# A change to a kernel

A Trainium2 kernel in raw Bass. Each change is traced through the code before it is run; then its result is given, and at the end why.

## The inputs

From the reference program:

~~~python
kernel_name = 'mk_flamingo_gated_d1_seqx_r4_0bcec6'
~~~

The reference program's inputs, by name, type and shape:

~~~text
x: float32 [2, 512, 1024]
ctx_4096: float32 [2, 1024, 1024]
g_xattn: float32 [1]
g_ffn: float32 [1]
L0_xattn_x1_scale: float32 [1]
L0_xattn_x1_zp: float32 [1]
L0_xattn_x2_scale: float32 [1]
L0_xattn_x2_zp: float32 [1]
L0_ffn_W_base: float32 [1024, 1024]
L0_ffn_b_base: float32 [1024]
L0_ffn_W_gate: float32 [8, 1024]
L0_ffn_W_thr: float32 [1024]
L0_ffn_b_thr: float32 [1]
L0_ffn_A_w: float32 [8, 16, 1024]
L0_ffn_B_w: float32 [8, 1024, 16]
~~~

## The kernel

This version passes the check below. Parts that the changes do not touch are left out, as marked.

~~~python
from contextlib import ExitStack
import concourse.bass as bass
from concourse import mybir
F32 = mybir.dt.float32
F32R = mybir.dt.float32r
BF16 = mybir.dt.bfloat16
ALU = mybir.AluOpType
ACT = mybir.ActivationFunctionType
AX = mybir.AxisListType
P = 128
ROUND = 12582912.0
QMAX = 255.0
# ... lines 13 to 16 left out
def gated_block(nc, x, ctx_in, g_x, g_f, x1_scale, x1_zp, x2_scale, x2_zp,
                W_base, b_base, W_gate, W_thr, b_thr, A_w, B_w, out):
    B, S, D = x.shape
    O = W_base.shape[0]
    E, R, _ = A_w.shape
    assert E * R == P and O == D
    KT = D // P
    MT = S // P
    T = B * MT
    H = 512
    NH = D // H
    KH = KT // NH
    CPH = KT // 2
    CPB = NH * CPH
    G = P + E + 1
    GP = G + G % 2
# ... lines 33 to 58 stand in the diff
        def sb(name, shape, dt=F32):
            return es.enter_context(nc.sbuf_tensor(name, shape, dt))
        def sem(name):
            return es.enter_context(nc.semaphore(name))
        xs = sb("xs", [P, T, D])
        q2 = sb("q2", [P, KT, D], BF16)
        ring = sb("ring", [P, NS, 2 * H])
        work = sb("work", [P, NW, D])
        q1 = sb("q1", [P, 2, D], BF16)
        q1T = sb("q1T", [P, KT, S], BF16)
        WTh = sb("WTh", [P, KT, WC], F32R)
        WTl = sb("WTl", [P, KT, WC], F32R)
        BTh = sb("BTh", [P, O], F32R)
        BTl = sb("BTl", [P, O], F32R)
        lnTh = sb("lnTh", [P, 2, D], F32R)
        lnTl = sb("lnTl", [P, 2, D], F32R)
# ... lines 75 to 77 left out
        colbc = sb("colbc", [P, D])
        tb = sb("tb", [P, O])
# ... lines 80 to 88 left out
        rt = sb("rt", [P, T])
        gt = sb("gt", [P, 2, 64])
        bank = [es.enter_context(nc.psum_tensor(f"bank{i}", [P, H], F32)) for i in range(8)]
        S1, Z1, S2, Z2, GX, GF, BT_ = [prm[:, i:i + 1] for i in range(7)]
        (R1, R2, TGX, TGF, SS, CA, D1, D1C, RROW, BROW, NBT, Z1D, D2) = [con[:, i:i + 1] for i in range(13)]
        s_scales = sem("s_scales")
        s_param = sem("s_param")
        s_recip = sem("s_recip")
        s_bias = sem("s_bias")
        x_loaded = [sem(f"x_loaded{t}") for t in range(T)]
        slot_loaded = [sem(f"slot_loaded{s}") for s in range(NS)]
        s_ident = sem("s_ident")
        pool_step = sem("pool_step")
        dve_step = sem("dve_step")
        act_step = sem("act_step")
        s_tanh = sem("s_tanh")
        s_const = sem("s_const")
        moments = [sem("ln1_moments"), sem("ln2_moments")]
        coefs = [sem("ln1_coefs"), sem("ln2_coefs")]
        q1_affine = sem("q1_affine")
        q1_ready = sem("q1_ready")
        ctx_affine = sem("ctx_affine")
        q2_ready = sem("q2_ready")
# ... lines 112 to 117 stand in the diff
        row_added = sem("row_added")
        ln_ready = sem("ln_ready")
        g_ready = sem("g_ready")
        max_ready = sem("max_ready")
        exp_ready = sem("exp_ready")
        hw_ready = sem("hw_ready")
        b_regrouped = sem("b_regrouped")
# ... lines 125 to 131 stand in the diff
        s_stored = sem("s_stored")
        block = es.enter_context(nc.Block())
        def source(key):
            kind, n = key
            dst = ring[:, slot_of[key], :]
            if kind == "ctx":
                b, h, k2 = n // CPB, n % CPB // CPH, n % CPH
                src = ctx_in[b, 2 * k2 * P:2 * (k2 + 1) * P, h * H:(h + 1) * H].rearrange("(k p) n -> p k n", p=P)
                return dst.rearrange("p (k n) -> p k n", k=2), src
            if kind == "A":
                return dst, A_w.rearrange("e r d -> (e r) d")
            if kind == "W":
                return dst, W_base[n * P:(n + 1) * P, :]
            if kind == "B":
                return (dst.rearrange("p (e c) -> p e c", e=E),
                        B_w.rearrange("e (p j) r -> p e (j r)", p=P))
        @block.sync
        def _(sp):
            def load_x(t):
                b, m = t // MT, t % MT
                sp.dma_start(xs[:, t, :], x[b, m * P:(m + 1) * P, :]).then_inc(x_loaded[t], 16)
            def load(n):
                key = chunks[n]
                if n >= NS:
                    old = chunks[n - NS]
                    if old[0] == "ctx":
                        sp.wait_ge(q2_ready, old[1] + 1)
                    elif old[0] == "B":
                        sp.wait_ge(b_regrouped, 1)
                    else:
                        last = (old[0], old[1], 0 if old[0] == "gates" else 1)
                        sp.wait_ge(flipped, flip_no[last] + 1)
                s = slot_of[key]
                if key[0] == "gates":
                    sp.dma_start(ring[0:E, s, :], W_gate).then_inc(slot_loaded[s], 16)
                    sp.dma_start(ring[E:E + 1, s, :], W_thr.rearrange("(a d) -> a d", a=1)).then_inc(gates_loaded, 16)
                else:
                    dst, src = source(key)
                    sp.dma_start(dst, src).then_inc(slot_loaded[s], 16)
            for t in range(MT):
                load_x(t)
            n_first = len(chunks) - CPB
            for n in range(n_first):
                if n == CPB:
                    sp.dma_start(tb[:, :], b_base.rearrange("(a d) -> a d", a=1).to_broadcast([P, O])).then_inc(s_bias, 16)
                load(n)
            for t in range(MT, T):
                load_x(t)
            for n in range(n_first, len(chunks)):
# ... lines 181 to 194 stand in the diff
                return src[:, :], lnTh[:, j, cols], lnTl[:, j, cols]
            if kind == "B":
                v = [t_[:, :].rearrange("k (p j) -> k j p", j=8)[:, 4 * i:4 * i + 4, :] for t_ in (BTh, BTl)]
                return src[:, :].rearrange("k (j p) -> k j p", j=4), v[0], v[1]
            if kind == "gates":
                s = src[:, 0:KT * 16].rearrange("p (k c) -> p k c", k=KT)[:, :, 0:E + 1]
                return s, WTh[:, :, P:G], WTl[:, :, P:G]
            c0 = 0 if kind == "A" else GP + n * P
# ... lines 203 to 209 stand in the diff
            def link(ins):
                n_step[0] += 1
                ins.then_inc(pool_step, 1)
                pool.wait_ge(pool_step, n_step[0])
            link(nc.gpsimd.memset(idf[:, :], 0.0))
            link(nc.gpsimd.affine_select(out=idf[:, :], in_=idf[:, :], compare_op=ALU.not_equal, fill=1.0,
                                         base=0, pattern=[[-1, P]], channel_multiplier=1))
            nc.gpsimd.tensor_copy(idb[:, :], idf[:, :]).then_inc(s_ident, 1)
            nc.gpsimd.memset(ones_b[:, :], 1.0).then_inc(s_ident, 1)
            link(nc.gpsimd.memset(mhalf[:, :], -0.5))
            if GP > G:
                nc.gpsimd.memset(WTh[:, :, G:GP].bitcast(F32), 0.0).then_inc(s_ident, 1)
                nc.gpsimd.memset(WTl[:, :, G:GP].bitcast(F32), 0.0).then_inc(s_ident, 1)
            def ln_coefs(i, t):
                pool.wait_ge(moments[i], t + 1)
                mean, var = mv[:, i, t, 0:1], mv[:, i, t, 1:2]
                ve, y, c, scale, bias = [cf[:, i, t, n:n + 1] for n in range(5)]
                link(nc.gpsimd.tensor_scalar(ve, var, EPS, None, ALU.add))
                link(nc.gpsimd.tensor_tensor(scale if i else y, ve, mhalf[:, :], ALU.pow))
                if i == 0:
                    link(nc.gpsimd.tensor_tensor(scale, y, R1, ALU.mult))
                    link(nc.gpsimd.tensor_tensor(c, mean, scale, ALU.mult))
                    nc.gpsimd.tensor_tensor(bias, Z1, c, ALU.subtract).then_inc(coefs[i], 1)
# ... lines 233 to 277 stand in the diff
                    kind, t = works[n - NW]
                    if kind == "q":
                        act.wait_ge(q1_ready, t + 1)
                    else:
                        act.wait_ge(flipped, flip_no["ln", t, 1] + 1)
                return work[:, n % NW, :]
            def affine_q1(t):
                w = work_free(("q", t))
                act.wait_ge(coefs[0], t + 1)
                nc.scalar.activation(w, xs[:, t, :], ACT.Identity, bias=cf[:, 0, t, 4:5],
                                     scale=cf[:, 0, t, 3:4]).then_inc(q1_affine, 1)
            def affine_ctx(c):
# ... lines 290 to 306 stand in the diff
                w = work_free(("n", t))
                act.wait_ge(coefs[1], t + 1)
                nc.scalar.activation(w, xs[:, t, :], ACT.Identity, bias=cf[:, 1, t, 4:5],
                                     scale=cf[:, 1, t, 3:4]).then_inc(ln_ready, 1)
            def gate_exps(t):
                j = t % 2
                g = bank[3 * j]
                act.wait_ge(g_ready, t + 1)
                act.wait_ge(max_ready, t + 1)
                nc.scalar.activation(gt[:, j, 2:3], g[:, G - 1:G], ACT.Exp, bias=NBT, scale=-1.0).then_inc(exp_ready, 1)
                nc.scalar.activation(gt[:, j, 8:8 + E], g[:, P:P + E], ACT.Exp, bias=gt[:, j, 1:2],
                                     accum_out=gt[:, j, 4:5]).then_inc(exp_ready, 1)
            def hw_split_hi(t):
# ... lines 320 to 366 stand in the diff
            def link(ins):
                n_step[0] += 1
                ins.then_inc(dve_step, 1)
                dve.wait_ge(dve_step, n_step[0])
            def ln_moments(i, t):
                if i == 0:
                    dve.wait_ge(x_loaded[t], 16)
                for h in range(NH):
                    if i == 1:
                        b, m = t // MT, t % MT
                        dve.wait_ge(x1_ready, (b * NH + h) * MT + m + 1)
                    ins = nc.vector.bn_stats(st[:, i, t, h, :], xs[:, t, h * H:(h + 1) * H])
                    ins.then_inc(dve_step, 1)
                    n_step[0] += 1
                dve.wait_ge(dve_step, n_step[0])
                nc.vector.bn_aggr(mv[:, i, t, :], st[:, i, t, :, :].rearrange("p a b -> p (a b)")).then_inc(moments[i], 1)
            def round_q1(t):
                dve.wait_ge(q1_affine, t + 1)
                w = work[:, work_no["q", t] % NW, :]
                link(nc.vector.tensor_scalar(w, w, QMAX, 0.0, ALU.min, ALU.max))
                if t >= 2:
# ... lines 388 to 403 stand in the diff
                s = ring[:, slot_of["ctx", c], :]
                link(nc.vector.tensor_scalar(s, s, QMAX, 0.0, ALU.min, ALU.max))
                if b:
                    dve.wait_ge(flipped, flip_no["cols", 0, h] + 1)
                    dve.wait_ge(prod_ready, (h + 1) * MT)
                nc.vector.tensor_scalar(q2[:, 2 * k2:2 * k2 + 2, h * H:(h + 1) * H],
# ... lines 410 to 431 stand in the diff
            def split_lo(key):
                dve.wait_ge(flip_hi, split_no[key] + 1)
                src, hi, lo = split_views(key)
                nc.vector.tensor_tensor(lo, src, hi.bitcast(F32), ALU.subtract).then_inc(flip_read, 1)
            def gate_max(t):
                j = t % 2
                dve.wait_ge(g_ready, t + 1)
                link(nc.vector.tensor_reduce(gt[:, j, 0:1], bank[3 * j][:, P:P + E], AX.X, ALU.max))
                nc.vector.tensor_scalar(gt[:, j, 1:2], gt[:, j, 0:1], -1.0, None, ALU.mult).then_inc(max_ready, 1)
            def gate_weights(t):
# ... lines 442 to 444 left out
                link(nc.vector.tensor_scalar(g[:, 3:4], g[:, 2:3], 1.0, None, ALU.add))
                link(nc.vector.reciprocal(g[:, 5:7], g[:, 3:5]))
                link(nc.vector.tensor_scalar(g[:, 7:8], g[:, 5:6], MAX_THRESHOLD, None, ALU.mult))
                link(nc.vector.tensor_scalar(g[:, 16:16 + E], g[:, 8:8 + E], g[:, 6:7], g[:, 7:8],
                                             ALU.mult, ALU.subtract))
                link(nc.vector.tensor_scalar(g[:, 24:24 + E], g[:, 16:16 + E], 0.0, 0.0, ALU.max, ALU.add,
                                             accum_out=g[:, 32:33]))
                link(nc.vector.tensor_scalar(g[:, 33:34], g[:, 32:33], 0.0, g[:, 32:33], ALU.is_equal, ALU.add))
                link(nc.vector.reciprocal(g[:, 34:35], g[:, 33:34]))
                link(nc.vector.tensor_scalar(g[:, 40:40 + E], g[:, 24:24 + E], g[:, 34:35], SCALING,
                                             ALU.mult, ALU.mult))
                if t:
                    dve.wait_ge(hw_flipped, t)
                nc.vector.tensor_tensor(hw[:, :].rearrange("p (e r) -> p e r", e=E),
                                        bank[3 * j][:, 0:P].rearrange("p (e r) -> p e r", e=E),
                                        g[:, 40:40 + E].unsqueeze(2).to_broadcast([P, E, R]),
                                        ALU.mult).then_inc(hw_ready, 1)
            def hw_split_lo(t):
                j = t % 2
                dve.wait_ge(hw_hi, t + 1)
                nc.vector.tensor_tensor(hwTl[:, :], bank[3 * j][:, 256:256 + P], hwTh[:, :].bitcast(F32),
# ... lines 466 to 554 stand in the diff
                for k in range(KT):
# ... lines 556 to 562 stand in the diff
                        ins = mm(pb[:, m:m + 1], q1T[:, k, m * P:(m + 1) * P], ones_b[:, 0:1],
                                 start=(k == 0), stop=(k == KT - 1))
                ins.then_inc(flipped, 1)
            def product(b, h):
                sums = flip_bank(("cols", b, h))
                for k in range(KT):
                    if k % 2 == 0:
                        pe.wait_ge(q2_ready, (b * NH + h) * CPH + k // 2 + 1)
# ... lines 571 to 579 stand in the diff
                            ins.then_inc(prod_ready, 1)
            def flip_weights(kind, n, i):
                pb = flip_bank((kind, n, i))
                s = ring[:, slot_of[kind, n], :]
                if i == 0:
                    arrived(pe, (kind, n))
                for k in range(KH):
                    ins = nc.tensor.transpose(pb[:, k * P:(k + 1) * P], s[:, (i * KH + k) * P:(i * KH + k + 1) * P],
                                              idf[:, :])
                ins.then_inc(flipped, 1)
            def flip_gates():
                arrived(pe, ("gates", 0))
                pe.wait_ge(gates_loaded, 16)
                pb = flip_bank(("gates", 0, 0))
                for k in range(KT):
                    ins = nc.tensor.transpose(pb[:, k * 16:k * 16 + E + 1],
                                              ring[0:E + 1, slot_of["gates", 0], k * P:(k + 1) * P],
                                              idf[0:E + 1, 0:E + 1])
                ins.then_inc(flipped, 1)
            def flip_B(i):
                pb = flip_bank(("B", 0, i))
                pe.wait_ge(b_regrouped, 1)
                for j in range(4):
                    ins = nc.tensor.transpose(pb[:, j * P:(j + 1) * P], colbc[:, (4 * i + j) * P:(4 * i + j + 1) * P],
                                              idf[:, :])
                ins.then_inc(flipped, 1)
            def flip_ln(t):
                pe.wait_ge(ln_ready, t + 1)
                s = work[:, work_no["n", t] % NW, :]
                for i in range(NH):
                    pb = flip_bank(("ln", t, i))
                    for k in range(KH):
                        ins = nc.tensor.transpose(pb[:, k * P:(k + 1) * P],
                                                  s[:, (i * KH + k) * P:(i * KH + k + 1) * P], idf[:, :])
# ... lines 614 to 620 stand in the diff
                    mm(o, hi, WTh[:, k, 0:GP], start=(k == 0), stop=False)
# ... lines 622 to 635 stand in the diff
                nc.tensor.transpose(bank[3 * j][:, 256:256 + P], hw[:, :], idf[:, :]).then_inc(hw_flipped, 1)
            def moe(t):
# ... lines 638 to 681 stand in the diff
def kernel(**inputs):
    import numpy as _np
    import concourse.bacc as _bacc
    from concourse import mybir as _mybir
    from concourse.bass_utils import run_bass_kernel_spmd as _run
    nc = _bacc.Bacc("TRN2", target_bir_lowering=False, num_devices=1)
# ... lines 688 to 697 left out
~~~

## The check

Each version is built for the chip and then run in the instruction-level simulator with its race detector on. The run must end, and the outputs must be finite and agree with the reference within bounds. A version can fail by a data race, a semaphore race, a deadlock, NaN or inf, wrong values, a read of memory that it has not written, or a refusal by the build. The simulator fills memory that was never written with NaN and refuses most reads of bytes that still belong to an earlier tile.

## Change 1, to the kernel above

~~~diff
--- before.py
+++ after.py
@@ -33,26 +33,46 @@
     WC = GP + O
     NS = 6
     NW = 3
-    A1_AFTER = 2
+    A1_AFTER = 3
+    WH = O // P // NH
     chunks = [("ctx", c) for c in range(CPB)] + [("A", 0), ("gates", 0)]
     chunks += [("W", o) for o in range(O // P)] + [("B", 0)]
     chunks += [("ctx", c) for c in range(CPB, B * CPB)]
     slot_of = {key: n % NS for n, key in enumerate(chunks)}
     turn_of = {key: n // NS + 1 for n, key in enumerate(chunks)}
     flips = [("q1", t) for t in range(MT)] + [("rows", 0), ("cols", 0, 0), ("cols", 0, 1)]
-    flips += [("A", 0, 0), ("A", 0, 1), ("gates", 0, 0)]
-    flips += [("W", o, i) for o in range(O // P) for i in range(NH)] + [("B", 0, 0), ("B", 0, 1)]
-    flips += [("ln", 0, 0), ("ln", 0, 1)]
+    early = [("A", 0, 0), ("A", 0, 1), ("gates", 0, 0)] + [("W", o, i) for o in range(WH) for i in range(NH)]
+    late = [("W", o, i) for o in range(WH, O // P) for i in range(NH)] + [("B", 0, 0), ("B", 0, 1)]
+    flips += early + [("ln", 0, 0), ("ln", 0, 1)] + late
     for t in range(T):
+        if t == A1_AFTER:
+            flips += [("rows", 1), ("cols", 1, 0), ("cols", 1, 1)]
+        if t + 1 == A1_AFTER:
+            flips += [("q1", MT + 2), ("q1", MT + 3)]
         if t + 1 < T:
             flips += [("ln", t + 1, 0), ("ln", t + 1, 1)]
-        if t + 1 == A1_AFTER:
-            flips += [("q1", m) for m in range(MT, T)] + [("rows", 1), ("cols", 1, 0), ("cols", 1, 1)]
+        if t + 2 == A1_AFTER:
+            flips += [("q1", MT), ("q1", MT + 1)]
     flip_no = {key: n for n, key in enumerate(flips)}
-    split_keys = [k for k in flips if k[0] in ("A", "gates", "W", "B", "ln")]
+    flip_bank_of, before_in_bank, last_in_bank = {}, {}, {}
+    for n, key in enumerate(flips):
+        if key in early:
+            i = (6, 7, 3, 4, 5, 0, 1, 2)[early.index(key) % 8]
+        elif key in late:
+            i = (3, 4, 5, 6, 7)[late.index(key) % 5]
+        else:
+            i = 6 + sum(k not in early and k not in late for k in flips[:n]) % 2
+        flip_bank_of[key] = i
+        before_in_bank[key] = last_in_bank.get(i)
+        last_in_bank[i] = key
+    copies = [k for k in flips if k[0] == "q1"]
+    reads = [k for k in flips if k[0] != "q1"]
+    split_keys = [k for k in reads if k[0] not in ("rows", "cols")]
+    copy_no = {key: n for n, key in enumerate(copies)}
+    read_no = {key: n for n, key in enumerate(reads)}
     split_no = {key: n for n, key in enumerate(split_keys)}
-    works = [("q", t) for t in range(MT)] + [("n", 0), ("n", 1), ("n", 2)] + [("q", t) for t in range(MT, T)]
-    works += [("n", t) for t in range(3, T)]
+    works = [("q", t) for t in range(MT)] + [("n", 0), ("n", 1), ("q", MT), ("q", MT + 1), ("n", 2)]
+    works += [("q", MT + 2), ("q", MT + 3)] + [("n", t) for t in range(3, T)]
     work_no = {key: n for n, key in enumerate(works)}
     es = ExitStack()
     with es:
@@ -112,6 +132,7 @@
         flipped = sem("flipped")
         flip_hi = sem("flip_hi")
         flip_read = sem("flip_read")
+        q1T_copied = sem("q1T_copied")
         prod_ready = sem("prod_ready")
         x1_part = sem("x1_part")
         x1_ready = sem("x1_ready")
@@ -125,7 +146,7 @@
         hw_flipped = sem("hw_flipped")
         hw_hi = sem("hw_hi")
         hw_lo = sem("hw_lo")
-        base_ready = sem("base_ready")
+        base_half = sem("base_half")
         xb_ready = sem("xb_ready")
         out_half = sem("out_half")
         gates_loaded = sem("gates_loaded")
@@ -181,14 +202,20 @@
                 load(n)
             for t in range(T):
                 b, m = t // MT, t % MT
-                sp.wait_ge(out_half, NH * (t + 1))
-                sp.dma_start(out[b, m * P:(m + 1) * P, :], xs[:, t, :]).then_inc(s_stored, 16)
-            sp.wait_ge(s_stored, 16 * T)
+                if t < T - 1:
+                    sp.wait_ge(out_half, NH * (t + 1))
+                    sp.dma_start(out[b, m * P:(m + 1) * P, :], xs[:, t, :]).then_inc(s_stored, 16)
+                else:
+                    for h in range(NH):
+                        sp.wait_ge(out_half, NH * t + h + 1)
+                        sp.dma_start(out[b, m * P:(m + 1) * P, h * H:(h + 1) * H],
+                                     xs[:, t, h * H:(h + 1) * H]).then_inc(s_stored, 16)
+            sp.wait_ge(s_stored, 16 * (T - 1 + NH))
         def arrived(eng, key):
             eng.wait_ge(slot_loaded[slot_of[key]], 16 * turn_of[key])
         def split_views(key):
             kind, n, i = key
-            src = bank[6 + flip_no[key] % 2]
+            src = bank[flip_bank_of[key]]
             if kind == "ln":
                 j = n % 2
                 cols = slice(i * H, (i + 1) * H)
@@ -203,7 +230,7 @@
             s = src[:, :].rearrange("p (k c) -> p k c", k=KH)
             return s, WTh[:, i * KH:(i + 1) * KH, c0:c0 + P], WTl[:, i * KH:(i + 1) * KH, c0:c0 + P]
         def prod_bank(h, m):
-            return m if h == 0 else (4 + m if m < 2 else m - 2)
+            return ((3, 4, 5, 0), (3, 4, 1, 2))[h][m]
         @block.gpsimd
         def _(pool):
             n_step = [0]
@@ -233,45 +260,41 @@
                 else:
                     link(nc.gpsimd.tensor_tensor(c, mean, scale, ALU.mult))
                     nc.gpsimd.tensor_scalar(bias, c, -1.0, None, ALU.mult).then_inc(coefs[i], 1)
-            def finish_x1(b, h):
-                pool.wait_ge(flip_read, flip_no["cols", b, h] + 1)
+            def add_columns(b, h, m):
+                if m == 0:
+                    pool.wait_ge(flip_read, read_no["cols", b, h] + 1)
+                pool.wait_ge(x1_part, (b * NH + h) * MT + m + 1)
+                part = xs[:, b * MT + m, h * H:(h + 1) * H]
+                nc.gpsimd.tensor_tensor(part, part, colbc[:, h * H:(h + 1) * H], ALU.add).then_inc(x1_ready, 1)
+            def after_product(b):
                 for m in range(MT):
-                    pool.wait_ge(x1_part, (b * NH + h) * MT + m + 1)
-                    part = xs[:, b * MT + m, h * H:(h + 1) * H]
-                    nc.gpsimd.tensor_tensor(part, part, colbc[:, h * H:(h + 1) * H], ALU.add).then_inc(x1_ready, 1)
+                    add_columns(b, 0, m)
+                for m in range(MT):
+                    add_columns(b, 1, m)
+                    if m:
+                        ln_coefs(1, b * MT + m - 1)
+                ln_coefs(1, b * MT + MT - 1)
             def add_bias(t):
-                pool.wait_ge(ln_ready, t + 1)
+                pool.wait_ge(row_added, t + 1)
                 nc.gpsimd.tensor_tensor(xs[:, t, :], xs[:, t, :], tb[:, :], ALU.add).then_inc(xb_ready, 1)
             pool.wait_ge(s_scales, 4 * 16)
             pool.wait_ge(s_recip, 1)
             for m in range(MT):
                 ln_coefs(0, m)
-            for h in range(NH):
-                finish_x1(0, h)
-            for m in range(MT):
-                ln_coefs(1, m)
+            after_product(0)
             pool.wait_ge(s_const, 2)
-            add_bias(0)
-            add_bias(1)
             for t in range(T):
                 if t == 0:
                     for m in range(MT, T):
                         ln_coefs(0, m)
                 if t == A1_AFTER:
-                    for h in range(NH):
-                        finish_x1(1, h)
-                    for m in range(MT, T):
-                        ln_coefs(1, m)
-                if t + 2 < T:
-                    add_bias(t + 2)
+                    after_product(1)
+                add_bias(t)
         @block.scalar
         def _(act):
             for i, p in enumerate((x1_scale, x1_zp, x2_scale, x2_zp, g_x, g_f, b_thr)):
                 act.dma_start(prm[:, i:i + 1], p.rearrange("(a d) -> a d", a=1).to_broadcast([P, 1])
                               ).then_inc(s_scales if i < 4 else s_param, 16)
-            act.wait_ge(s_param, 3 * 16)
-            nc.scalar.activation(TGX, GX, ACT.Tanh).then_inc(s_tanh, 1)
-            nc.scalar.activation(TGF, GF, ACT.Tanh).then_inc(s_tanh, 1)
             def work_free(key):
                 n = work_no[key]
                 if n >= NW:
@@ -290,17 +313,24 @@
                 arrived(act, ("ctx", c))
                 s = ring[:, slot_of["ctx", c], :]
                 nc.scalar.activation(s, s, ACT.Identity, bias=Z2, scale=R2).then_inc(ctx_affine, 1)
-            def add_row_term(b):
-                act.wait_ge(flip_read, flip_no["rows", b] + 1)
-                for t in range(b * MT, (b + 1) * MT):
-                    if t == b * MT:
-                        act.wait_ge(q1_affine, (b + 1) * MT)
-                    nc.scalar.activation(xs[:, t, :], xs[:, t, :], ACT.Identity, bias=rt[:, t:t + 1],
-                                         scale=1.0).then_inc(row_added, 1)
+            def add_row_term(t):
+                if t % MT == 0:
+                    act.wait_ge(flip_read, read_no["rows", t // MT] + 1)
+                act.wait_ge(ln_ready, t + 1)
+                nc.scalar.activation(xs[:, t, :], xs[:, t, :], ACT.Identity, bias=rt[:, t:t + 1],
+                                     scale=1.0).then_inc(row_added, 1)
+            def copy_q1T(t):
+                m = t % MT
+                act.wait_ge(flipped, flip_no["q1", t] + 1)
+                if t >= MT and m == 0:
+                    act.wait_ge(prod_ready, NH * MT)
+                nc.scalar.copy(q1T[:, :, m * P:(m + 1) * P],
+                               bank[flip_bank_of["q1", t]][:, :].bitcast(BF16).rearrange("p (k c) -> p k c", k=KT)
+                               ).then_inc(q1T_copied, 1)
             def split_hi(key):
                 act.wait_ge(flipped, flip_no[key] + 1)
                 if key[0] == "ln" and key[1] >= 2:
-                    act.wait_ge(base_ready, key[1] - 1)
+                    act.wait_ge(base_half, NH * (key[1] - 1))
                 src, hi, _ = split_views(key)
                 nc.scalar.copy(hi, src).then_inc(flip_hi, 1)
             def normalise(t):
@@ -320,47 +350,68 @@
                 j = t % 2
                 act.wait_ge(hw_flipped, t + 1)
                 if t:
-                    act.wait_ge(base_ready, t)
+                    act.wait_ge(base_half, NH * t)
                 nc.scalar.copy(hwTh[:, :], bank[3 * j][:, 256:256 + P]).then_inc(hw_hi, 1)
             for t in range(MT):
                 affine_q1(t)
             act.wait_ge(s_recip, 2)
-            for c in range(CPB):
+            for c in range(CPH):
                 affine_ctx(c)
-                if c == 3:
-                    add_row_term(0)
-            for key in split_keys[:3]:
+                copy_q1T(c)
+            for c in range(CPH, CPB):
+                affine_ctx(c)
+            act.wait_ge(s_param, 3 * 16)
+            nc.scalar.activation(TGX, GX, ACT.Tanh).then_inc(s_tanh, 1)
+            nc.scalar.activation(TGF, GF, ACT.Tanh).then_inc(s_tanh, 1)
+            for key in early:
                 split_hi(key)
-            for key in split_keys[3:3 + NH * (O // P)]:
-                split_hi(key)
-                if key == ("W", 3, 1):
+                if key == ("W", 0, 1):
                     normalise(0)
-                    normalise(1)
-            arrived(act, ("B", 0))
-            act.wait_ge(x1_ready, NH * MT)
-            nc.scalar.copy(colbc[:, :].rearrange("p (j e r) -> p e j r", j=8, e=E),
-                           ring[:, slot_of["B", 0], :].rearrange("p (e j r) -> p e j r", e=E, j=8)
-                           ).then_inc(b_regrouped, 1)
-            for key in (("B", 0, 0), ("B", 0, 1), ("ln", 0, 0), ("ln", 0, 1)):
-                split_hi(key)
             act.wait_ge(s_const, 2)
+            split_hi(("ln", 0, 0))
+            split_hi(("ln", 0, 1))
             for t in range(T):
+                if t + 1 < T and t + 1 != MT:
+                    normalise(t + 1)
+                if t == 0:
+                    for key in late[:2]:
+                        split_hi(key)
                 gate_exps(t)
+                if t == 0:
+                    for key in late[2:8]:
+                        split_hi(key)
+                    arrived(act, ("B", 0))
+                    act.wait_ge(x1_ready, NH * MT)
+                    nc.scalar.copy(colbc[:, :].rearrange("p (j e r) -> p e j r", j=8, e=E),
+                                   ring[:, slot_of["B", 0], :].rearrange("p (e j r) -> p e j r", e=E, j=8)
+                                   ).then_inc(b_regrouped, 1)
+                    split_hi(late[8])
+                    split_hi(late[9])
+                add_row_term(t)
+                if t + 1 == A1_AFTER:
+                    copy_q1T(MT + 2)
+                    copy_q1T(MT + 3)
+                hw_split_hi(t)
+                if t + 1 == MT:
+                    normalise(t + 1)
                 if t + 1 < T:
                     split_hi(("ln", t + 1, 0))
                     split_hi(("ln", t + 1, 1))
-                if t + 2 < T:
-                    normalise(t + 2)
-                hw_split_hi(t)
-                if t == 0:
-                    for m in range(MT, T):
-                        affine_q1(m)
-                    for c in range(CPB, CPB + NS):
+                if t + 3 == A1_AFTER:
+                    affine_q1(MT)
+                    affine_q1(MT + 1)
+                if t + 2 == A1_AFTER:
+                    for c in range(CPB, CPB + 2):
                         affine_ctx(c)
-                if t == 1:
-                    for c in range(CPB + NS, 2 * CPB):
+                    copy_q1T(MT)
+                    affine_q1(MT + 2)
+                    copy_q1T(MT + 1)
+                    affine_q1(MT + 3)
+                    for c in range(CPB + 2, CPB + 5):
                         affine_ctx(c)
-                    add_row_term(1)
+                if t + 1 == A1_AFTER:
+                    for c in range(CPB + 5, 2 * CPB):
+                        affine_ctx(c)
         @block.vector
         def _(dve):
             n_step = [0]
@@ -388,16 +439,6 @@
                     dve.wait_ge(flipped, flip_no["q1", t - 2] + 1)
                 nc.vector.tensor_scalar(q1[:, t % 2, :], w, ROUND, ROUND + CENTRE,
                                         ALU.add, ALU.subtract).then_inc(q1_ready, 1)
-            def copy_q1T(t):
-                u = flip_no["q1", t]
-                m = t % MT
-                dve.wait_ge(flipped, u + 1)
-                if t >= MT and m == 0:
-                    dve.wait_ge(prod_ready, NH * MT)
-                    dve.wait_ge(flipped, flip_no["rows", 0] + 1)
-                nc.vector.tensor_copy(q1T[:, :, m * P:(m + 1) * P],
-                                      bank[6 + u % 2][:, :].bitcast(BF16).rearrange("p (k c) -> p k c", k=KT)
-                                      ).then_inc(flip_read, 1)
             def round_ctx(c):
                 b, h, k2 = c // CPB, c % CPB // CPH, c % CPH
                 dve.wait_ge(ctx_affine, c + 1)
@@ -410,22 +451,19 @@
                                         s.rearrange("p (k n) -> p k n", k=2),
                                         ROUND, ROUND + CENTRE, ALU.add, ALU.subtract).then_inc(q2_ready, 1)
             def row_term(b):
-                u = flip_no["rows", b]
-                dve.wait_ge(flipped, u + 1)
-                nc.vector.tensor_scalar(rt[:, b * MT:(b + 1) * MT], bank[6 + u % 2][:, 0:MT], RROW, BROW,
+                dve.wait_ge(flipped, flip_no["rows", b] + 1)
+                nc.vector.tensor_scalar(rt[:, b * MT:(b + 1) * MT], bank[flip_bank_of["rows", b]][:, 0:MT], RROW, BROW,
                                         ALU.mult, ALU.add).then_inc(flip_read, 1)
             def col_term(b, h):
-                u = flip_no["cols", b, h]
-                dve.wait_ge(flipped, u + 1)
+                dve.wait_ge(flipped, flip_no["cols", b, h] + 1)
                 if b:
                     dve.wait_ge(x1_ready, (h + 1) * MT)
-                nc.vector.tensor_scalar(colbc[:, h * H:(h + 1) * H], bank[6 + u % 2][:, :], D1C, None,
+                nc.vector.tensor_scalar(colbc[:, h * H:(h + 1) * H], bank[flip_bank_of["cols", b, h]][:, :], D1C, None,
                                         ALU.mult).then_inc(flip_read, 1)
             def add_product(b, h):
                 for m in range(MT):
                     n = (b * NH + h) * MT + m
                     dve.wait_ge(prod_ready, n + 1)
-                    dve.wait_ge(row_added, b * MT + m + 1)
                     part = xs[:, b * MT + m, h * H:(h + 1) * H]
                     nc.vector.scalar_tensor_tensor(out=part, in0=bank[prod_bank(h, m)][:, :], scalar=CA, in1=part,
                                                    op0=ALU.mult, op1=ALU.add).then_inc(x1_part, 1)
@@ -466,89 +504,106 @@
                                         ALU.subtract).then_inc(hw_lo, 1)
             def finish(t):
                 j = t % 2
-                dve.wait_ge(base_ready, t + 1)
                 dve.wait_ge(xb_ready, t + 1)
                 for h in range(NH):
+                    dve.wait_ge(base_half, NH * t + h + 1)
                     part = xs[:, t, h * H:(h + 1) * H]
-                    ins = nc.vector.scalar_tensor_tensor(out=part, in0=bank[3 * j + 1 + h][:, :], scalar=TGF,
-                                                         in1=part, op0=ALU.mult, op1=ALU.add)
-                    ins.then_inc(out_half, 1)
+                    nc.vector.scalar_tensor_tensor(out=part, in0=bank[3 * j + 1 + h][:, :], scalar=TGF, in1=part,
+                                                   op0=ALU.mult, op1=ALU.add).then_inc(out_half, 1)
             ln_moments(0, 0)
             dve.wait_ge(s_scales, 4 * 16)
             nc.vector.reciprocal(R1, S1).then_inc(s_recip, 1)
             nc.vector.reciprocal(R2, S2).then_inc(s_recip, 1)
             for t in range(1, MT):
                 ln_moments(0, t)
-            for t in range(MT):
-                round_q1(t)
-                copy_q1T(t)
-                if t >= 2:
-                    round_ctx(t - 2)
-            dve.wait_ge(s_param, 3 * 16)
-            dve.wait_ge(s_tanh, 2)
+            round_q1(0)
+            round_q1(1)
+            round_ctx(0)
+            round_q1(2)
+            round_q1(3)
+            round_ctx(1)
+            round_ctx(2)
             link(nc.vector.tensor_scalar(D1, Z1, -1.0, CENTRE, ALU.mult, ALU.add))
             link(nc.vector.tensor_scalar(D2, Z2, -1.0, CENTRE, ALU.mult, ALU.add))
             link(nc.vector.tensor_tensor(SS, S1, S2, ALU.mult))
+            round_ctx(3)
+            round_ctx(4)
+            round_ctx(5)
+            round_ctx(6)
+            round_ctx(7)
+            dve.wait_ge(s_param, 3 * 16)
+            dve.wait_ge(s_tanh, 2)
             link(nc.vector.tensor_tensor(CA, SS, TGX, ALU.mult))
             link(nc.vector.tensor_tensor(D1C, CA, D1, ALU.mult))
             link(nc.vector.tensor_tensor(RROW, CA, D2, ALU.mult))
             link(nc.vector.tensor_tensor(Z1D, RROW, D1, ALU.mult))
             link(nc.vector.tensor_scalar(BROW, Z1D, float(D), None, ALU.mult))
-            nc.vector.tensor_scalar(NBT, BT_, -1.0, None, ALU.mult).then_inc(s_const, 1)
-            round_ctx(2)
+            link(nc.vector.tensor_scalar(NBT, BT_, -1.0, None, ALU.mult))
             row_term(0)
-            for c in range(3, CPB - 2):
-                round_ctx(c)
-            round_ctx(CPB - 2)
-            round_ctx(CPB - 1)
             col_term(0, 0)
             add_product(0, 0)
             col_term(0, 1)
             add_product(0, 1)
-            for t in range(MT):
-                ln_moments(1, t)
+            ln_moments(1, 0)
             dve.wait_ge(s_bias, 16)
-            nc.vector.tensor_scalar(tb[:, :], tb[:, :], TGF, None, ALU.mult).then_inc(s_const, 1)
-            for key in split_keys[:split_no["ln", 1, 0]]:
+            nc.vector.tensor_scalar(tb[:, :], tb[:, :], TGF, None, ALU.mult).then_inc(s_const, 2)
+            for key in early:
                 split_lo(key)
+                if key == ("W", 0, 1):
+                    ln_moments(1, 1)
+            split_lo(("ln", 0, 0))
+            split_lo(("ln", 0, 1))
             for t in range(T):
+                if t and t != A1_AFTER:
+                    finish(t - 1)
+                if t == 0:
+                    for key in late[:2]:
+                        split_lo(key)
                 gate_max(t)
+                if t == 0:
+                    split_lo(late[2])
                 gate_weights(t)
+                if t == 0:
+                    for key in late[3:]:
+                        split_lo(key)
+                    ln_moments(1, 2)
+                    ln_moments(1, 3)
+                hw_split_lo(t)
                 if t + 1 < T:
                     split_lo(("ln", t + 1, 0))
                     split_lo(("ln", t + 1, 1))
-                hw_split_lo(t)
-                if t == 0:
+                if t + 3 == A1_AFTER:
                     for m in range(MT, T):
                         ln_moments(0, m)
+                if t + 2 == A1_AFTER:
                     round_q1(MT)
                     round_q1(MT + 1)
-                finish(t)
+                    for c in range(CPB, CPB + 2):
+                        round_ctx(c)
+                    round_q1(MT + 2)
+                    round_q1(MT + 3)
+                    round_ctx(CPB + 2)
                 if t + 1 == A1_AFTER:
-                    for c in range(CPB, CPB + CPH):
+                    for c in range(CPB + 3, CPB + 8):
                         round_ctx(c)
-                    copy_q1T(MT)
-                    round_q1(MT + 2)
-                    copy_q1T(MT + 1)
-                    round_q1(MT + 3)
-                    copy_q1T(MT + 2)
-                    copy_q1T(MT + 3)
+                    finish(t)
                     row_term(1)
-                    for c in range(CPB + CPH, 2 * CPB):
-                        round_ctx(c)
                     for h in range(NH):
                         col_term(1, h)
                         add_product(1, h)
                     for m in range(MT, T):
                         ln_moments(1, m)
+            finish(T - 1)
         @block.tensor
         def _(pe):
             mm = nc.tensor.matmul
             def flip_bank(key):
-                u = flip_no[key]
-                if u >= 2:
-                    pe.wait_ge(flip_read, u - 1)
-                return bank[6 + u % 2]
+                old = before_in_bank[key]
+                if old and old in copy_no:
+                    pe.wait_ge(q1T_copied, copy_no[old] + 1)
+                elif old:
+                    pe.wait_ge(flip_read, read_no[old] + 1)
+                return bank[flip_bank_of[key]]
             def flip_q1(t):
                 pe.wait_ge(q1_ready, t + 1)
                 pb = flip_bank(("q1", t))[:, :].bitcast(BF16)
@@ -556,7 +611,7 @@
                     ins = nc.tensor.transpose(pb[:, k * P:(k + 1) * P], q1[:, t % 2, k * P:(k + 1) * P], idb[:, :])
                 ins.then_inc(flipped, 1)
             def row_sums(b):
-                pe.wait_ge(flip_read, flip_no["q1", (b + 1) * MT - 1] + 1)
+                pe.wait_ge(q1T_copied, (b + 1) * MT)
                 pb = flip_bank(("rows", b))
                 for m in range(MT):
                     for k in range(KT):
@@ -571,9 +626,9 @@
                     ins = mm(sums[:, :], ones_b[:, :], q2[:, k, h * H:(h + 1) * H], start=(k == 0), stop=(k == KT - 1))
                     if k == KT - 1:
                         ins.then_inc(flipped, 1)
-                    for m in range(MT):
-                        if k == 0 and h == 1 and m >= 2:
-                            pe.wait_ge(x1_part, b * NH * MT + m - 1)
+                    for m in ((2, 3, 0, 1) if h and k == 0 else range(MT)):
+                        if k == 0 and h == 1 and m < 2:
+                            pe.wait_ge(x1_part, b * NH * MT + m + 1)
                         ins = mm(bank[prod_bank(h, m)][:, :], q1T[:, k, m * P:(m + 1) * P],
                                  q2[:, k, h * H:(h + 1) * H], start=(k == 0), stop=(k == KT - 1))
                         if k == KT - 1:
@@ -614,7 +669,7 @@
                     ins.then_inc(flipped, 1)
             def gates(t):
                 j = t % 2
-                pe.wait_ge(flip_read, flip_no["ln", t, 1] + 1)
+                pe.wait_ge(flip_read, read_no["ln", t, 1] + 1)
                 for k in range(KT):
                     hi, lo = lnTh[:, j, k * P:(k + 1) * P], lnTl[:, j, k * P:(k + 1) * P]
                     o = bank[3 * j][:, 0:GP]
@@ -622,14 +677,13 @@
                     mm(o, hi, WTl[:, k, 0:GP], start=False, stop=False)
                     ins = mm(o, lo, WTh[:, k, 0:GP], start=False, stop=(k == KT - 1))
                 ins.then_inc(g_ready, 1)
-            def base(t, k0, k1):
-                j = t % 2
-                for k in range(k0, k1):
-                    hi, lo = lnTh[:, j, k * P:(k + 1) * P], lnTl[:, j, k * P:(k + 1) * P]
-                    for a, w in ((hi, WTh), (hi, WTl), (lo, WTh)):
-                        for h in range(NH):
-                            mm(bank[3 * j + 1 + h][:, :], a, w[:, k, GP + h * H:GP + (h + 1) * H],
-                               start=(k == 0 and a is hi and w is WTh), stop=False)
+            def base(t, h, k):
+                j = t % 2
+                hi, lo = lnTh[:, j, k * P:(k + 1) * P], lnTl[:, j, k * P:(k + 1) * P]
+                o, cols = bank[3 * j + 1 + h][:, :], slice(GP + h * H, GP + (h + 1) * H)
+                mm(o, hi, WTh[:, k, cols], start=(k == 0), stop=False)
+                mm(o, hi, WTl[:, k, cols], start=False, stop=False)
+                mm(o, lo, WTh[:, k, cols], start=False, stop=False)
             def flip_hw(t):
                 j = t % 2
                 pe.wait_ge(hw_ready, t + 1)
@@ -638,44 +692,61 @@
                 j = t % 2
                 pe.wait_ge(hw_lo, t + 1)
                 hi, lo = hwTh[:, :], hwTl[:, :]
-                for n, (a, w) in enumerate(((hi, BTh), (hi, BTl), (lo, BTh))):
-                    for h in range(NH):
-                        ins = mm(bank[3 * j + 1 + h][:, :], a, w[:, h * H:(h + 1) * H], start=False, stop=(n == 2))
-                ins.then_inc(base_ready, 1)
+                for h in range(NH):
+                    o, cols = bank[3 * j + 1 + h][:, :], slice(h * H, (h + 1) * H)
+                    mm(o, hi, BTh[:, cols], start=False, stop=False)
+                    mm(o, hi, BTl[:, cols], start=False, stop=False)
+                    mm(o, lo, BTh[:, cols], start=False, stop=True).then_inc(base_half, 1)
             pe.wait_ge(s_ident, 2 + 2 * (GP > G))
             for t in range(MT):
                 flip_q1(t)
             row_sums(0)
             for h in range(NH):
                 product(0, h)
+            pe.wait_ge(x1_part, NH * MT)
             flip_weights("A", 0, 0)
             flip_weights("A", 0, 1)
             flip_gates()
-            for o in range(O // P):
+            for o in range(WH):
                 for i in range(NH):
                     flip_weights("W", o, i)
-            flip_B(0)
-            flip_B(1)
             flip_ln(0)
-            pe.wait_ge(x1_part, NH * MT)
+            pe.wait_ge(flip_read, read_no[early[-1]] + 1)
             for t in range(T):
+                if t == A1_AFTER:
+                    row_sums(1)
+                    pe.wait_ge(hw_lo, t)
+                    pe.wait_ge(out_half, NH * (t - 1))
+                    product(1, 0)
+                    pe.wait_ge(out_half, NH * t)
+                    product(1, 1)
+                    pe.wait_ge(x1_part, 2 * NH * MT)
                 if t >= 2:
                     pe.wait_ge(out_half, NH * (t - 1))
+                if t == 1:
+                    pe.wait_ge(flip_read, read_no[late[-1]] + 1)
                 gates(t)
+                for k in range(KT):
+                    base(t, 0, k)
+                    if t == 0:
+                        flip_weights(*late[k])
+                if t == 0:
+                    flip_B(0)
+                    flip_B(1)
+                if t + 1 == A1_AFTER:
+                    flip_q1(MT + 2)
+                    flip_q1(MT + 3)
+                flip_hw(t)
                 if t + 1 < T:
                     flip_ln(t + 1)
-                base(t, 0, KT // 2)
-                flip_hw(t)
-                base(t, KT // 2, KT)
+                if t == 0:
+                    pe.wait_ge(flip_read, read_no[late[-1]] + 1)
+                for k in range(KT):
+                    base(t, 1, k)
+                if t + 2 == A1_AFTER:
+                    flip_q1(MT)
+                    flip_q1(MT + 1)
                 moe(t)
-                if t + 1 == A1_AFTER:
-                    pe.wait_ge(out_half, NH * (t + 1))
-                    for m in range(MT, T):
-                        flip_q1(m)
-                    row_sums(1)
-                    for h in range(NH):
-                        product(1, h)
-                    pe.wait_ge(x1_part, 2 * NH * MT)
 _INS = ['x', 'ctx_4096', 'g_xattn', 'g_ffn', 'L0_xattn_x1_scale', 'L0_xattn_x1_zp', 'L0_xattn_x2_scale',
         'L0_xattn_x2_zp', 'L0_ffn_W_base', 'L0_ffn_b_base', 'L0_ffn_W_gate', 'L0_ffn_W_thr', 'L0_ffn_b_thr',
         'L0_ffn_A_w', 'L0_ffn_B_w']
~~~

### Trace

1. Hunks in order, with D=O=1024, KT=8, NH=2, MT=4, T=8 (B=2), CPH=4, CPB=8.
 - Schedule tables: `A1_AFTER = 3`, `early` (11 keys), `late` (10 keys), a bank per flip, separate `copy_no` and `read_no`, new `works` order.
 - Semaphores: `q1T_copied` added, `base_ready` becomes `base_half`.
 - SP: the last output tile is stored in halves, final wait 16*9.
 - `split_views` takes `flip_bank_of`; `prod_bank` becomes ((3,4,5,0),(3,4,1,2)).
 - Pool: column adds interleaved with `ln_coefs(1, ..)`; `add_bias` waits on `row_added`.
 - ACT: tanh moved, `copy_q1T` moved here from DVE, row term after normalise, main loop reordered.
 - DVE: reordered; `add_product` loses its `row_added` wait; `s_const` gets one increment of 2.
 - PE: bank waits, order of `product`, `base` by half, late weights inside t=0.

2. Flip order. `flips` is q1 0-3, rows0, cols00, cols01, early, ln0, late, ln1, ln2, q1 4, q1 5, q1 6, q1 7, ln3, rows1, cols10, cols11, ln4 and on. PE issues `flip_q1`, `row_sums`, `product`, A, gates, W0-3, `flip_ln(0)`; at t=0 `flip_weights(*late[k])`, `flip_B`, `flip_ln(1)`; at t=1 ln2 then q1 4, 5; at t=2 q1 6, 7 then ln3; at t=3 rows1 and both cols, then ln4. The single counter `flipped` agrees everywhere.

3. Do `flip_hi` and `flip_read` follow their indices? ACT splits early, ln0, late[:2], late[2:8], late[8], late[9], ln1. DVE does rows0, cols00, cols01, early, ln0, late[:2], late[2], late[3:], ln1; then ln2, ln3, rows1, cols10, cols11, ln4. That is the order of `reads`. `q1T_copied` rises for tiles 0-3, then 4, 5 at t=1 and 6, 7 at t=2, matching `copy_no`.

4. Banks. Early uses 6,7,3,4,5,0,1,2,6,7,3. Banks 3,4,5,0,1,2 have no earlier flip, so `flip_bank` emits no wait for gates, W0, W1 and W2,0. Could these overwrite unread products? `pe.wait_ge(x1_part, NH * MT)` precedes `flip_weights("A", 0, 0)`, and all eight DVE reads are then over. ln0 takes 7 and 6 after W3,0 and W2,1. Before `gates(0)` writes bank 0, PE waits for `early[-1]`. Late uses 3,4,5,6,7 twice, each behind the key before it in its bank, while t=0 accumulates in banks 1 and 2. `gates(1)` in bank 3 waits for `late[-1]`. No two engines meet in one bank: each lo split waits on `flip_hi`, and PE waits on `flip_read`.

5. Accumulation. `first_mm` clears a whole bank's bits on the written quadrants, by the Trainium skill's PSUM page. Are groups broken by the interleaved transposes? `base(0, 0, k)` adds into bank 1, late flips go to 3-7, `flip_hw` into bank 0 after the gate group has ended. Bank 2 starts at `base(0, 1, 0)` with `start=(k == 0)`. `moe` then adds to both without start. No group loses its bits.

6. Product banks. h=1, k=0 visits m=2,3,0,1; banks 1 and 2 are free, banks 3 and 4 wait `x1_part` at 1 and 2. At k=7 the order is 0..3, so `prod_ready` counts n+1 correctly. For b=1, banks 4 and 5 need finish(1), `out_half` 4; banks 3 and 0 need the hw reads of tiles 1 and 2, `hw_lo` 3; banks 1 and 2 need `out_half` 6. All three waits stand there.

7. Row term. `add_product` no longer waits for it, and LN moments are taken without it. Does that alter the normalised value? `rt[:, t:t + 1]` is one constant per row, which mean subtraction removes and variance ignores. It is added to `xs` after `ln_ready`, before `add_bias` (`row_added`) and `finish` (`xb_ready`), so the residual has it. The lost wait also ordered ACT's affine read of xs before DVE's write; the chain q1_affine, q1_ready, flip, copy, prod_ready still does.

8. Start-up cycles. DVE `round_ctx(0)` stands between `round_q1(1)` and `round_q1(2)`; ACT reaches `affine_ctx(0)` after four `affine_q1`, whose fourth needs only `q1_ready` 1. `copy_q1T(2)` needs round 2, which needs only flip 0. Tanh follows ctx 7 on ACT and DVE waits for it after `round_ctx(7)`. `row_term(0)` then follows, and `product(0, 1)` obtains x1_part 1 from `add_product(0, 0)`. This closes.

9. t=0. Pool's `add_columns(0,1,3)` sits behind `ln_coefs(1,1)`, which needs `ln_moments(1,1)`. DVE runs that after split W0,1; it needs x1_ready 6, posted before `ln_coefs(1,0)`. So x1_ready reaches 8 and ACT's B regroup proceeds. DVE `split_lo(late[2])` needs ACT past `gate_exps(0)`, whose `max_ready` was already posted. `ln_moments(1,2)` and `(1,3)` follow and release Pool, then `ln_moments(0, 4..7)` serve `ln_coefs(0, ..)` before `add_bias(0)`; `finish(0)` comes only at t=1. No cycle.

10. Work slots. Indices: n0=4, n1=5, q4=6, q5=7, n2=8, q6=9, q7=10, n3=11, n4=12. ACT calls them in that order: q4, q5 at the end of t=0, normalise(2), q6, q7 at t=1, normalise(3), and normalise(4) after `hw_split_hi(3)`. q6 needs q1_ready 5 and q7 needs 6; DVE rounds 4 and 5 before anything that needs q6. n4 needs q1_ready 7, given at t=1.

11. Second half. ctx 13 is chunk 24 and waits `b_regrouped`; 14 and 15 wait q2_ready 9 and 10, given by rounds 8 and 9 at t=1. ACT takes ctx 13-15 at t=2 and DVE rounds 11-15 there. `copy_q1T(4)` waits prod_ready 8, behind every old q1T read, row sums included. `flip_ln(3)` in bank 7 waits for copy 7, which ACT does before `hw_split_hi(2)`. `finish(2)` is done once, in the `t + 1 == A1_AFTER` tail, and skipped at t=3. Pool's interleave for tiles 4-7 gets x1_ready 13 before `ln_coefs(1,4)`.

12. Reused operands. `split_hi` of ln t waits `base_half` 2*(t-1), which is tile t-2 complete. `hw_split_hi(t)` waits 2*t, so hwTh and hwTl are free. colbc is overwritten for b=1 only after the B splits, which follow the B transposes. `base(0,1)` reads W4-7 columns after the wait on `late[-1]`.

13. Operands. ACT `copy` reads bf16 from PSUM, which the Trainium skill allows at element alignment, into SBUF. `then_inc(s_const, 2)`: can a waiter see a partial value? The only visible jump is 0 to 2, both visible waiters ask 2, and NBT before it is linked. The overview's constraint names increments of 1 for compute semaphores; whether the builder refuses 2 is not shown, a residual risk.

14. Stores: 7 full tiles plus 2 halves give 144, equal to the wait. The riskiest new access is the unwaited early flips into product banks, closed by `pe.wait_ge(x1_part, NH * MT)`. Every count traced agrees and no cycle was found, so the forecast is a pass.

Verdict before the run: it passes the check (chance of passing: 85 in 100).

### Result

The version passed the check.

## Why change 1 passed

A near version failed with a data race:

~~~text
PsumBankConflict: PSUM bank conflict (core 0): DVE READ(bank3) and the earlier PE WRITE(bank3) both use PSUM bank 3, partitions 0-31, and nothing orders them: the earlier instruction is PE instruction #143 and engine DVE is only synchronized with PE instructions through #141.
Prior Instruction I-1369 :  PE Matmult out=[dt.float32@bank3_set:[[512, 128], [1, 512]]] in=[dt.bfloat16@q2_set+7680:[[8192, 128], [1, 512]], dt.bfloat16@q1T_set+3584:[[4096, 128], [1, 128]]] start_tensor_calc=False stop_tensor_calc=True tile_size=(128, 128) tile_position=(0, 0)  update:S[prod_ready]++1
[cut]
~~~

From that version to this one:

~~~diff
--- before.py
+++ after.py
@@ -555,7 +555,7 @@
             split_lo(("ln", 0, 1))
             for t in range(T):
-                if t:
+                if t and t != A1_AFTER:
                     finish(t - 1)
-                else:
+                if t == 0:
                     for key in late[:2]:
                         split_lo(key)
@@ -587,5 +587,5 @@
                     for c in range(CPB + 3, CPB + 8):
                         round_ctx(c)
-                if t + 1 == A1_AFTER:
+                    finish(t)
                     row_term(1)
                     for h in range(NH):
@@ -627,5 +627,5 @@
                     if k == KT - 1:
                         ins.then_inc(flipped, 1)
-                    for m in ((2, 3, 0, 1) if h else range(MT)):
+                    for m in ((2, 3, 0, 1) if h and k == 0 else range(MT)):
                         if k == 0 and h == 1 and m < 2:
                             pe.wait_ge(x1_part, b * NH * MT + m + 1)
~~~

The weak place is the count on `prod_ready`. `product` posts one increment per finished `m`, and `add_product` takes the value `n + 1`, with `n = (b * NH + h) * MT + m`, to mean that tile `m` is done. The code's rule: finishing matmuls must post in ascending `m`.

For `h == 1` the order is rotated at `k == 0`, so that banks 1 and 2 start while DVE empties banks 3 and 4. The line `for m in ((2, 3, 0, 1) if h and k == 0 else range(MT)):` confines this to `k == 0`; at k=7 increments come as m=0,1,2,3.

The near version had `if h else`, so at k=7 it posted in the order 2,3,0,1. The message's matmul reads q2 at 7680 = 7*1024+512 (k=7, h=1) and q1T at 3584 = 7*512 (m=0). It writes bank 3, which is `prod_bank(1, 0)`, and carries `prod_ready`. By the counts, the unordered DVE read is `add_product(0, 1)` at m=0, waiting for 5. That value came from m=2, two matmuls earlier, which fits #141 against #143. The Trainium skill makes a TensorE write and a VectorE read of one bank and quadrant at the same time a collision.

The trace in hindsight. The forecast was right. Step 6 decided it: "At k=7 the order is 0..3, so `prod_ready` counts n+1 correctly" is the fact whose breach the message reports. The diff's `finish(t)` lines mend a separate wait cycle, which the message does not report: in the near version `finish(2)` stands after `col_term(1, 1)`, whose flip PE posts only after `out_half` 6. Step 11 is false at "`flip_ln(3)` in bank 7 waits for copy 7": seventeen keys outside `early` and `late` precede ("ln", 3, 0), giving bank 7, where the previous flip is ("q1", 6). The wait there is `q1T_copied` 7, met by tile 6's copy; tile 7's copy guards bank 6. The order still holds. Step 14 names the early flips as riskiest, while the near failure lay in the product order. The pass settles for the build and simulator step 13's doubt about `then_inc(s_const, 2)`; a chip run was not run.

To carry over. When a loop that posts one shared counter is reordered, check that the last trip, where the increments are made, still finishes items in the order that the waiter's index assumes.
